# A change to a kernel

A Trainium2 kernel in Tile for eight cores. Each change is traced through the code before it is run; then its result is given, and at the end why.

## The kernel

This version passes the check below. Parts that the changes do not touch are left out, as marked.

~~~python
from contextlib import ExitStack
import concourse.bass as bass
import concourse.tile as tile
from concourse import mybir
from concourse.libnrt import PhysicalAddress, logical_to_physical_core_id
from concourse.masks import make_identity
BF = mybir.dt.bfloat16
F32 = mybir.dt.float32
ALU = mybir.AluOpType
ACTF = mybir.ActivationFunctionType
AX = mybir.AxisListType
CORES = ("core_a", "core_b", "hbm")
POOL, PE, ACT, DVE = (mybir.EngineType.Pool, mybir.EngineType.PE, mybir.EngineType.Activation, mybir.EngineType.DVE)
def input_shard_spec():
    return {
        "x": (None, CORES, None),
        "ctx_768": (CORES, None, None),
        "L0_ffn_w1_e": (CORES, None, None),
        "L0_ffn_w3_e": (CORES, None, None),
        "L0_ffn_w2_e": (CORES, None, None),
    }
def kernel(tc, ins, outs):
    nc = tc.nc
    out = outs[0]
    G = [list(range(8))]
    I = {k.replace("L0_", ""): v[tuple(slice(None) for _ in v.shape)] for k, v in ins.items()}
    with ExitStack() as es:
        con = es.enter_context(tc.sbuf_pool(name="con", bufs=1))
        wk = es.enter_context(tc.sbuf_pool(name="wk", bufs=2))
        nc.scalar.preload_act_table_set("natural_log_exp_and_others")
        vec = con.tile([16, 256], BF, name="vec")
        nc.vector.memset(vec[:], 0.0)
        ident = con.tile([128, 128], BF, name="ident")
        nc.vector.memset(ident[:], 1.0)
        kM = con.tile([128, 2, 8, 512], BF, name="kM")
        vaug = con.tile([128, 4, 16, 17], BF, name="vaug")
        low = con.tile([128, 4, 4], F32, name="low")
        upp = con.tile([128, 4, 4], F32, name="upp")
        with tc.manual_schedule(engines={POOL}):
            for m, n in enumerate(("attn_mu_k", "attn_mu_v", "attn_mu_r")):
                nc.gpsimd.dma_start(out=vec[m:m + 1, :], in_=I[n].unsqueeze(0))
            nc.gpsimd.affine_select(out=ident[:], in_=ident[:], pattern=[[-1, 128]], base=0, channel_multiplier=1,
                                    compare_op=ALU.is_equal, fill=0.0)
            nc.gpsimd.memset(vaug[:, :, :, 16:17], 1.0)
            nc.gpsimd.memset(low[:], 0.0)
            nc.gpsimd.memset(upp[:], 0.0)
            for i in range(4):
                if i > 0:
                    nc.gpsimd.memset(low[:, i, 0:i], 1.0)
                if i < 3:
                    nc.gpsimd.memset(upp[:, i, i + 1:4], 1.0)
            nc.gpsimd.memset(kM[:].rearrange("p c h k -> p (c h k)").bitcast(F32), 0.0)
        wz = con.tile([128, 512], BF, name="wz")
        nc.vector.memset(wz[:], 0.0)
        xin = con.tile([128, 4, 256], BF, name="xin")
        nc.sync.dma_start(out=xin[:], in_=I["x"].rearrange("t (b i) d -> (t b) i d", i=4))
        wa = con.tile([128, 4, 2, 256], BF, name="wa")
        for m, n in enumerate(("attn_Wk", "attn_Wv", "attn_Wr", "attn_W_out")):
            (nc.scalar, nc.sync)[m % 2].dma_start(out=wa[:, m], in_=I[n].rearrange("(o p) d -> p o d", p=128))
            if m == 1:
                nc.sync.dma_start(out=vec[3:4, :], in_=I["attn_w"].unsqueeze(0))
            if m == 2:
                nc.scalar.dma_start(out=vec[4:5, :], in_=I["attn_u"].unsqueeze(0))
        for m, n in enumerate(("xattn_bq", "xattn_bk", "xattn_bv", "xattn_bo")):
            nc.sync.dma_start(out=vec[5 + m:6 + m, :], in_=I[n].unsqueeze(0))
        ctx = con.tile([128, 4, 192], BF, name="ctx")
        nc.sync.dma_start(out=ctx[:], in_=I["ctx_768"].rearrange("b (k p) d -> p (b k) d", p=128))
        wkx = con.tile([128, 2, 256], BF, name="wkx")
        wvx = con.tile([128, 2, 256], BF, name="wvx")
        wqx = con.tile([128, 2, 256], BF, name="wqx")
        wox = con.tile([128, 2, 256], BF, name="wox")
        for t, n in ((wkx, "xattn_Wk"), (wvx, "xattn_Wv")):
            nc.sync.dma_start(out=t[:, 0], in_=I[n][0:128])
            nc.sync.dma_start(out=t[0:64, 1], in_=I[n][128:192])
        we1 = con.tile([128, 2, 256], BF, name="we1")
        we3 = con.tile([128, 2, 256], BF, name="we3")
        we2 = con.tile([128, 2, 2, 128], BF, name="we2")
        nc.sync.dma_start(out=we1[:], in_=I["ffn_w1_e"].rearrange("e f h -> f e h"))
        nc.sync.dma_start(out=we3[:], in_=I["ffn_w3_e"].rearrange("e f h -> f e h"))
        for e in range(2):
            nc.sync.dma_start(out=we2[:, e], in_=I["ffn_w2_e"][e].rearrange("(o p) f -> p o f", p=128))
        for t, n in ((wqx, "xattn_Wq"), (wox, "xattn_Wo")):
            nc.sync.dma_start(out=t[:], in_=I[n].rearrange("(c p) d -> p c d", p=128))
        wg = con.tile([16, 256], BF, name="wg")
        nc.sync.dma_start(out=wg[:], in_=I["ffn_w_gate"][:, :])
        wsh = con.tile([128, 3, 2, 256], BF, name="wsh")
        for m, n in enumerate(("ffn_w1_s", "ffn_w3_s", "ffn_w2_s")):
            nc.sync.dma_start(out=wsh[:, m], in_=I[n].rearrange("(o p) d -> p o d", p=128))
        mine = con.tile([128, 1536], BF, name="mine")
        wall = con.tile([128, 8, 1536], BF, name="wall")
        xs = con.tile([128, 2, 8, 2, 2, 16], BF, name="xs")
        xr = con.tile([128, 2, 8, 2, 2, 16], BF, name="xr")
        ysend = con.tile([128, 4, 256], BF, name="ysend")
        gat = con.tile([128, 4, 8, 256], BF, name="gat")
        xT = con.tile([128, 2, 32, 16], BF, name="xT")
        EK = con.tile([128, 2, 2, 2, 16, 17], BF, name="EK")
        nc.vector.memset(EK[:].rearrange("p h c k b t -> p (h c k b) t")[:, :, 0:1], 0.0)
        m01 = con.tile([128, 32, 17], BF, name="m01")
        nc.vector.memset(m01[:], 1.0)
        nc.vector.memset(m01[:, :, 0:1], 0.0)
        mhalf = con.tile([128, 1], F32, name="mhalf")
        nc.vector.memset(mhalf[:], -0.5)
        eb = con.tile([128, 16], F32, name="eb")
        nc.vector.memset(eb[:], 2.718281828459045)
        epsb = con.tile([128, 1], F32, name="epsb")
        nc.vector.memset(epsb[:], 1e-5)
        onec = con.tile([128, 1], BF, name="onec")
        nc.vector.memset(onec[:], 1.0)
        cc = es.enter_context(tc.collective(
            replica_groups=G, shared_outs=[wall[:], xr[:], gat[:]], sems=7))
        vT = con.tile([128, 2, 16], F32, name="vT")
        omu = con.tile([128, 2, 3], F32, name="omu")
        dec = con.tile([128, 2, 3], F32, name="dec")
        wT = con.tile([128, 3, 2, 256], BF, name="wT")
        w1 = con.tile([128, 3, 2, 256], BF, name="w1")
        w2 = con.tile([128, 3, 2, 256], BF, name="w2")
        wo = con.tile([128, 2, 256], BF, name="wo")
        amask = con.tile([128, 2, 544], F32, name="amask")
        S = con.tile([128, 2, 2, 544], F32, name="S")
        O = con.tile([128, 2, 2, 2, 256], BF, name="O")
        E = con.tile([128, 2, 512], F32, name="E")
        sgr = con.tile([128, 2, 512], BF, name="sgr")
        D = con.tile([128, 2, 512], F32, name="D")
        rd = con.tile([128, 2, 512], BF, name="rd")
        ns = con.tile([128, 2, 512], BF, name="ns")
        y = con.tile([128, 2, 2, 256], BF, name="y")
        ctxT = con.tile([128, 2, 512], BF, name="ctxT")
        wsT = con.tile([128, 3, 2, 256], BF, name="wsT")
        wgT = con.tile([128, 2, 16], BF, name="wgT")
        bvb = con.tile([128, 2], BF, name="bvb")
        boc = con.tile([128, 2], F32, name="boc")
        bqs = con.tile([128, 2], F32, name="bqs")
        kb = con.tile([128, 2, 512], BF, name="kb")
        def stat(p):
            mv = wk.tile([128, 2], F32, name="mv", tag="mv", bufs=6)
            st = wk.tile([128, 6], F32, name="st", tag="st", bufs=4)
            nc.vector.bn_stats(out=st[:], in_=p)
            nc.vector.bn_aggr(out=mv[:], in_=st[:])
            return mv
        def rstd(mv):
            rs = wk.tile([128, 1], F32, name="rs", tag="rs", bufs=6)
            nc.vector.tensor_scalar(out=rs[:], in0=mv[:, 1:2], scalar1=1e-5, scalar2=None, op0=ALU.add)
            nc.gpsimd.tensor_tensor(out=rs[:], in0=rs[:], in1=mhalf[:], op=ALU.pow)
            return rs
        def normalise(dst, p, mv, rs):
            nc.vector.tensor_scalar(out=dst, in0=p, scalar1=mv[:, 0:1], scalar2=rs[:], op0=ALU.subtract, op1=ALU.mult)
        es.enter_context(tc.manual_schedule(engines={PE}))
        with tc.psum_pool(name="psA", bufs=1) as ps, tc.manual_schedule(engines={ACT, DVE, POOL}):
            def trt(dt=BF):
                return ps.tile([128, 512 if dt == F32 else 1024], dt, name="tr", tag="tr", bufs=2)
            def mmt():
                return ps.tile([128, 512], F32, name="mm", tag="mm", bufs=6)
            def trm():
                return ps.tile([128, 1024], BF, name="trm", tag="mm", bufs=6)
# ... lines 155 to 163 left out
            def w_T(m):
                t = trm()
                for d in range(2):
                    for o in range(2):
                        nc.tensor.transpose(t[:, d * 256 + o * 128:d * 256 + (o + 1) * 128], wa[:, m, o, d * 128:(d + 1) * 128], ident[:])
                nc.scalar.copy(out=wT[:, m].rearrange("p d f -> p (d f)"), in_=t[:, 0:512])
            def w_out_T():
                t = trt()
                for d in range(2):
                    for o in range(2):
                        nc.tensor.transpose(t[:, d * 256 + o * 128:d * 256 + (o + 1) * 128], wa[:, 3, o, d * 128:(d + 1) * 128], ident[:])
                nc.scalar.copy(out=wo[:].rearrange("p c d -> p (c d)"), in_=t[:, 0:512])
            def ctx_T():
                for n, w in ((0, 128), (1, 64)):
                    t = trt()
                    for k in range(4):
                        nc.tensor.transpose(t[0:w, k * 128:(k + 1) * 128], ctx[:, k, n * 128:n * 128 + w], ident[:])
                    nc.scalar.copy(out=ctxT[0:w, n], in_=t[0:w, 0:512])
# ... lines 182 to 192 left out
            def mix(m):
                for d in range(2):
                    nc.vector.tensor_scalar(out=w1[:, m, d], in0=wT[:, m, d], scalar1=vT[:, d, m:m + 1], scalar2=None, op0=ALU.mult)
                    nc.vector.tensor_scalar(out=w2[:, m, d], in0=wT[:, m, d], scalar1=omu[:, d, m:m + 1], scalar2=None, op0=ALU.mult)
            def a_mask(c):
                nc.vector.tensor_scalar(out=amask[:, c], in0=m01[:].rearrange("p b t -> p (b t)"), scalar1=dec[:, c, 1:2], scalar2=None, op0=ALU.mult)
            pkvr = [[], []]
            def proj(h, m):
                p = mmt()
                pkvr[h].append(p)
                for c in range(2):
                    pc = p[:, c * 256:(c + 1) * 256].rearrange("p (b t) -> p b t", t=16)
                    for d, w in ((0, w1), (0, w2), (1, w2), (1, w1)):
                        prev = w is w2
                        nc.tensor.matmul(pc[:, :, 1:16] if prev else pc, lhsT=w[:, m, d, c * 128:(c + 1) * 128],
                                         rhs=xT[:, d, h * 16:(h + 1) * 16, 0:15 if prev else 16], start=d == 0 and not prev, stop=d == 1 and not prev)
            def exp_k(h):
                for c in range(2):
                    nc.scalar.activation(out=EK[:, h, c, 0, :, 1:17], in_=pkvr[h][0][:, c * 256:(c + 1) * 256].rearrange("p (b t) -> p b t", t=16), func=ACTF.Exp)
            def sig_r(h):
                nc.scalar.activation(out=E[:, h], in_=pkvr[h][2][:], func=ACTF.Exp, scale=-1.0)
                nc.scalar.activation(out=E[:, h], in_=E[:, h], func=ACTF.Ln, bias=1.0)
                nc.scalar.activation(out=sgr[:, h], in_=E[:, h], func=ACTF.Exp, scale=-1.0)
            def ekv(h, c):
                nc.vector.tensor_tensor(out=EK[:, h, c, 1, :, 1:17], in0=pkvr[h][1][:, c * 256:(c + 1) * 256].rearrange("p (b t) -> p b t", t=16),
                                        in1=EK[:, h, c, 0, :, 1:17], op=ALU.mult)
            def scan(h, c):
                nc.vector.tensor_tensor_scan(out=S[:, h, c], data0=amask[:, c], data1=EK[:, h, c].rearrange("p k b t -> p (k b t)"),
                                             initial=0.0, op0=ALU.mult, op1=ALU.add)
            def outs_(h, c):
                nc.vector.scalar_tensor_tensor(
                    out=O[:, h, c].rearrange("p k (b t) -> p (k b) t", t=16), in0=EK[:, h, c].rearrange("p k b t -> p (k b) t")[:, :, 1:17],
                    scalar=dec[:, c, 2:3], in1=S[:, h, c].rearrange("p (kb t) -> p kb t", t=17)[:, :, 0:16], op0=ALU.mult, op1=ALU.add)
            def ratio(h, c):
                f = slice(c * 256, (c + 1) * 256)
                nc.gpsimd.tensor_tensor(out=ns[:, h, f], in0=O[:, h, c, 1], in1=sgr[:, h, f], op=ALU.mult)
                nc.scalar.activation(out=D[:, h, f], in_=O[:, h, c, 0], func=ACTF.Ln)
                nc.scalar.activation(out=rd[:, h, f], in_=D[:, h, f], func=ACTF.Exp, scale=-1.0)
            def yy(h, c):
                f = slice(c * 256, (c + 1) * 256)
                nc.vector.tensor_tensor(out=y[:, h, c], in0=ns[:, h, f], in1=rd[:, h, f], op=ALU.mult)
            po = [[], []]
            ln1 = [[], []]
            x1 = con.tile([128, 2, 2, 256], BF, name="x1")
            def wout(h):
                for i in range(2):
                    p = mmt()
                    po[h].append(p)
                    q = p[:, 0:256]
                    for c in range(2):
                        nc.tensor.matmul(q, lhsT=y[:, h, c, i * 128:(i + 1) * 128], rhs=wo[:, c], start=c == 0, stop=False)
                    for c in range(2):
                        nc.tensor.matmul(q[:, c * 128:(c + 1) * 128], lhsT=xT[:, c, h * 16 + i * 8:h * 16 + i * 8 + 8].rearrange("p b t -> p (b t)"), rhs=ident[:], start=False, stop=c == 1)
            def ln1_stat(h):
                mv = wk.tile([128, 2, 2], F32, name="mv2", tag="mv2", bufs=2)
                rs = wk.tile([128, 2], F32, name="rs2", tag="rs2", bufs=2)
                sts = [wk.tile([128, 6], F32, name="st2", tag="st2", bufs=4) for _ in range(2)]
                for i in range(2):
                    nc.vector.bn_stats(out=sts[i][:], in_=po[h][i][:, 0:256])
                for i in range(2):
                    nc.vector.bn_aggr(out=mv[:, i], in_=sts[i][:])
                nc.scalar.activation(out=rs[:], in_=mv[:, :, 1], func=ACTF.Ln, bias=epsb[:])
                nc.scalar.activation(out=rs[:], in_=rs[:], func=ACTF.Exp, scale=-0.5)
                ln1[h] = (mv, rs)
            def ln1_norm(h):
                mv, rs = ln1[h]
                nb = wk.tile([128, 1], F32, name="nb", tag="nb", bufs=2)
                nc.vector.scalar_tensor_tensor(out=nb[:], in0=mv[:, 1, 0:1], scalar=-1.0, in1=rs[:, 1:2], op0=ALU.mult, op1=ALU.mult)
                nc.scalar.activation(out=x1[:, h, 1], in_=po[h][1][:, 0:256], func=ACTF.Identity, scale=rs[:, 1:2], bias=nb[:])
                nc.vector.tensor_scalar(out=x1[:, h, 0], in0=po[h][0][:, 0:256], scalar1=mv[:, 0, 0:1], scalar2=rs[:, 0:1], op0=ALU.subtract, op1=ALU.mult)
            def x1_send(h):
                ts = [trt(), trt()]
                for i in range(2):
                    for c in range(2):
                        nc.tensor.transpose(ts[i][:, c * 128:(c + 1) * 128], x1[:, h, i, c * 128:(c + 1) * 128], ident[:])
                for i in range(2):
                    eng = nc.scalar.copy if i else nc.vector.tensor_copy
                    eng(out=xs[:, h].rearrange("p s t c b -> p c (s t) b")[:, :, :, i * 8:(i + 1) * 8],
                        in_=ts[i][:, 0:256].rearrange("p (c b t) -> p c t b", c=2, t=16))
                cc.remote_dma_broadcast_einops(
                    xr[:, h].rearrange("p r t c b -> p r (t c b)"), xs[:, h].rearrange("p s t c b -> p s (t c b)"),
                    remote_sem=cc.sems[1 + h], rearrange="R p S f -> S p R f")
            def k_proj():
                for c in range(2):
                    p = trt(F32)
                    nc.tensor.matmul(p[:], lhsT=wkx[:, 0, c * 128:(c + 1) * 128], rhs=ctxT[:, 0], start=True, stop=False)
                    nc.tensor.matmul(p[:], lhsT=wkx[0:64, 1, c * 128:(c + 1) * 128], rhs=ctxT[0:64, 1], start=False, stop=True)
                    nc.scalar.activation(out=kb[:, c], in_=p[:], func=ACTF.Identity, bias=vT[:, c, 6:7])
                for hh in range(8):
                    nc.sync.dma_start(out=kM[16 * hh:16 * hh + 16, :, hh, :], in_=kb[16 * hh:16 * hh + 16])
            vps = {}
            def v_proj(k2):
                p = vps[k2] = mmt()
                for j in range(2):
                    k = k2 * 2 + j
                    nc.tensor.matmul(p[:, j * 256:(j + 1) * 256], lhsT=ctxT[:, 0, k * 128:(k + 1) * 128], rhs=wvx[:, 0], start=True, stop=False)
                    nc.tensor.matmul(p[:, j * 256:(j + 1) * 256], lhsT=ctxT[0:64, 1, k * 128:(k + 1) * 128], rhs=wvx[0:64, 1], start=False, stop=True)
            def v_out(k2):
                p = vps[k2]
                nc.scalar.copy(out=vaug[:, k2 * 2:k2 * 2 + 2, :, 0:16].rearrange("p k h d -> p (k h) d"), in_=p[:].rearrange("p (h d) -> p h d", d=16))
            def experts_T(e):
                t = trt()
                for k in range(2):
                    nc.tensor.transpose(t[:, k * 128:(k + 1) * 128], we1[:, e, k * 128:(k + 1) * 128], ident[:])
                    nc.tensor.transpose(t[:, 256 + k * 128:256 + (k + 1) * 128], we3[:, e, k * 128:(k + 1) * 128], ident[:])
                    nc.tensor.transpose(t[:, 512 + k * 128:512 + (k + 1) * 128], we2[:, e, k], ident[:])
                nc.scalar.copy(out=mine[:, e * 768:(e + 1) * 768], in_=t[:, 0:768])
            def bias_col():
                nc.vector.tensor_copy(out=bvb[:], in_=vT[:, :, 7])
                nc.vector.tensor_scalar(out=bqs[:], in0=vT[:, :, 5], scalar1=0.25, scalar2=None, op0=ALU.mult)
                p = trt(F32)
                for c in range(2):
                    for k in range(2):
                        nc.tensor.matmul(p[:, c:c + 1], lhsT=wox[:, k, c * 128:(c + 1) * 128], rhs=bvb[:, k:k + 1], start=k == 0, stop=k == 1)
                nc.vector.tensor_tensor(out=boc[:], in0=p[:, 0:2], in1=vT[:, :, 8], op=ALU.add)
            mix(0)
            proj(0, 0)
            exp_k(0)
# ... lines 311 to 313 left out
            mix(2)
            proj(0, 2)
            w_out_T()
            ekv(0, 0)
            scan(0, 0)
            proj(1, 0)
            sig_r(0)
# ... lines 321 to 363 left out
        qT = con.tile([128, 2, 2, 256], BF, name="qT")
        on = con.tile([128, 4, 256], BF, name="on")
        oT = con.tile([128, 4, 2, 128], BF, name="oT")
        x2 = con.tile([128, 4, 256], BF, name="x2")
        x2T = con.tile([128, 4, 2, 128], BF, name="x2T")
        xcp = con.tile([128, 2, 2, 256], BF, name="xcp")
        rec = con.tile([128, 4, 16], F32, name="rec")
        wB = con.tile([128, 4, 16, 128], BF, name="wB")
        ez = con.tile([128, 4, 16], F32, name="ez")
        comb = con.tile([128, 4, 16], BF, name="comb")
        o_ = out.rearrange("(r t) (h p) d -> t h p r d", t=2, p=128)
        with tc.psum_pool(name="psX", bufs=1, reuse_waits="tile") as ps:
            P = {"ps": ps}
            def bank2():
                return ps.tile([128, 2, 512], F32, name="b2", tag="b2", bufs=2)
            def bank1(tag="b1"):
                return P["ps"].tile([128, 512], F32, name=tag, tag=tag, bufs=2)
            def misc(dt=F32):
                return P["ps"].tile([128, 512 if dt == F32 else 1024], dt, name="misc", tag="misc", bufs=2)
            for c in range(2):
# ... lines 384 to 389 left out
                if c == 0:
                    nc.vector.tensor_scalar(out=q, in0=pq[:, 0], scalar1=0.25, scalar2=bqs[:, 0:1], op0=ALU.mult, op1=ALU.add)
                else:
                    nc.scalar.activation(out=q, in_=pq[:, 0], func=ACTF.Identity, scale=0.25, bias=bqs[:, 1:2])
            for b in range(2):
                for c in range(2):
                    nc.gpsimd.tensor_scalar(out=xcp[:, b, c, :].rearrange("p (r h q) -> p r h q", r=8, h=2),
                                            in0=xr[:, :, :, b, c, :].rearrange("p h r q -> p r h q"), scalar1=boc[:, c:c + 1], scalar2=None, op0=ALU.add)
            def shared_T(m):
                t = misc(BF)
                if m == 3:
                    for c in range(2):
                        nc.tensor.transpose(t[:, c * 16:(c + 1) * 16], wg[:, c * 128:(c + 1) * 128], ident[0:16, 0:16])
                    nc.vector.tensor_copy(out=wgT[:].rearrange("p c e -> p (c e)"), in_=t[:, 0:32])
                    return
                for k in range(2):
                    for o in range(2):
                        nc.tensor.transpose(t[:, k * 256 + o * 128:k * 256 + (o + 1) * 128], wsh[:, m, o, k * 128:(k + 1) * 128], ident[:])
                nc.vector.tensor_copy(out=wsT[:, m].rearrange("p k f -> p (k f)"), in_=t[:, 0:512])
            opt, ptt, accs = {}, {}, {}
            def scores(n):
                u, c, g = n // 4, n % 4 // 2, n % 2
                b, qt = u // 2, u % 2
                sc = bank2()
                for i in range(4):
                    for kt in range(2):
                        nc.tensor.matmul(sc[:, i // 2, (i % 2) * 256 + kt * 128:(i % 2) * 256 + (kt + 1) * 128],
                                         lhsT=kM[:, c, 4 * g + i, b * 256 + kt * 128:b * 256 + (kt + 1) * 128],
                                         rhs=qT[:, c, b, qt * 128:(qt + 1) * 128], start=True, stop=True)
                pt = wk.tile([128, 4, 2, 128], BF, name="pt", tag="pt", bufs=4)
                nc.scalar.activation(out=pt[:].rearrange("p i k q -> p (i k q)"), in_=sc[:].rearrange("p a q -> p (a q)"), func=ACTF.Exp)
                ptt[n] = pt
            def pv(n):
                u, c, g = n // 4, n % 4 // 2, n % 2
                if n % 4 == 0:
                    opt[u] = bank1()
                op = opt[u][:, 0:272].rearrange("p (h d) -> p h d", d=17)
                for i in range(4):
                    hh = c * 8 + 4 * g + i
                    for kt in range(2):
                        nc.tensor.matmul(op[:, hh, :], lhsT=ptt[n][:, i, kt, :], rhs=vaug[:, u // 2 * 2 + kt, hh, :], start=kt == 0, stop=kt == 1)
                if n % 4 == 3:
                    nc.vector.reciprocal(out=rec[:, u], in_=op[:, :, 16])
                    nc.vector.tensor_tensor(out=on[:, u].rearrange("p (h d) -> p h d", d=16), in0=op[:, :, 0:16],
                                            in1=rec[:, u].unsqueeze(2).to_broadcast([128, 16, 16]), op=ALU.mult)
            def post_a(u):
                t = misc(BF)
                for c in range(2):
                    nc.tensor.transpose(t[:, c * 128:(c + 1) * 128], on[:, u, c * 128:(c + 1) * 128], ident[:])
                (nc.scalar.copy if u == 3 else nc.vector.tensor_copy)(out=oT[:, u].rearrange("p c q -> p (c q)"), in_=t[:, 0:256])
            def post_b(u):
                b, qt = u // 2, u % 2
                p = misc()
                q = p[:, 0:256]
                for c in range(2):
                    nc.tensor.matmul(q, lhsT=oT[:, u, c], rhs=wox[:, c], start=c == 0, stop=False)
                for c in range(2):
                    nc.tensor.matmul(q[:, c * 128:(c + 1) * 128], lhsT=xcp[:, b, c, qt * 128:(qt + 1) * 128], rhs=ident[:], start=False, stop=c == 1)
                mv = stat(q)
                normalise(x2[:, u], q, mv, rstd(mv))
            def post_c(u):
                t = misc(BF)
                for c in range(2):
                    nc.tensor.transpose(t[:, c * 128:(c + 1) * 128], x2[:, u, c * 128:(c + 1) * 128], ident[:])
                (nc.scalar.copy if u >= 2 else nc.vector.tensor_copy)(out=x2T[:, u].rearrange("p c q -> p (c q)"), in_=t[:, 0:256])
            def gate_z(u, on_pool=False):
                z = misc()
                for c in range(2):
                    nc.tensor.matmul(z[:, 0:16], lhsT=x2T[:, u, c], rhs=wgT[:, c], start=c == 0, stop=c == 1)
                if u < 3 and not on_pool:
                    nc.scalar.activation(out=ez[:, u], in_=z[:, 0:16], func=ACTF.Exp, scale=-1.0)
                else:
                    nc.vector.tensor_scalar(out=ez[:, u], in0=z[:, 0:16], scalar1=-1.0, scalar2=None, op0=ALU.mult)
                    nc.gpsimd.tensor_tensor(out=ez[:, u], in0=eb[:], in1=ez[:, u], op=ALU.pow)
            def gate_a(u):
                def tmp(shape, name):
                    return wk.tile(shape, F32, name=name, tag=name, bufs=3)
                V = nc.vector
                s, hi, lo, h3, gs = tmp([128, 16], "s"), tmp([128, 4, 2], "hi"), tmp([128, 4, 2], "lo"), tmp([128, 4, 3], "h3"), tmp([128, 4], "gs")
                df, bt, rank, msd, rp = tmp([128, 4, 4], "df"), tmp([128, 4, 8], "bt"), tmp([128, 4], "rank"), tmp([128, 20], "msd"), tmp([128, 20], "rp")
                top, ws, sel = tmp([128, 8], "top"), tmp([128, 1], "ws"), tmp([128, 16], "sel")
                s4 = s[:].rearrange("p (g e) -> p g e", e=4)
                return [
                    lambda: V.memset(msd[:, 16:20], 2.0),
                    lambda: V.tensor_scalar(out=ez[:, u], in0=ez[:, u], scalar1=1.0, scalar2=None, op0=ALU.add),
                    lambda: V.reciprocal(out=s[:], in_=ez[:, u]),
                    lambda: V.tensor_tensor(out=hi[:], in0=s4[:, :, 0:2], in1=s4[:, :, 2:4], op=ALU.max),
                    lambda: V.tensor_tensor(out=lo[:], in0=s4[:, :, 0:2], in1=s4[:, :, 2:4], op=ALU.min),
                    lambda: V.tensor_tensor(out=h3[:, :, 2], in0=hi[:, :, 0], in1=hi[:, :, 1], op=ALU.add),
                    lambda: V.tensor_tensor(out=h3[:, :, 0:2], in0=hi[:], in1=lo[:], op=ALU.add),
                    lambda: V.tensor_reduce(out=gs[:], in_=h3[:], axis=AX.X, op=ALU.max),
                    lambda: V.tensor_tensor(out=df[:], in0=gs[:].unsqueeze(1).to_broadcast([128, 4, 4]), in1=gs[:].unsqueeze(2).to_broadcast([128, 4, 4]), op=ALU.subtract),
                    lambda: V.scalar_tensor_tensor(out=bt[:, :, 0:4], in0=df[:], scalar=0.0, in1=low[:], op0=ALU.is_ge, op1=ALU.mult),
                    lambda: V.scalar_tensor_tensor(out=bt[:, :, 4:8], in0=df[:], scalar=0.0, in1=upp[:], op0=ALU.is_gt, op1=ALU.mult),
                    lambda: V.tensor_reduce(out=rank[:], in_=bt[:], axis=AX.X, op=ALU.add),
                    lambda: V.scalar_tensor_tensor(out=msd[:, 0:16].rearrange("p (g e) -> p g e", e=4), in0=rank[:].unsqueeze(2).to_broadcast([128, 4, 4]),
                                                   scalar=1.5, in1=s4, op0=ALU.is_lt, op1=ALU.mult),
                    lambda: V.max(out=top[:], in_=msd[:]),
                    lambda: V.tensor_reduce(out=ws[:], in_=top[:, 4:8], axis=AX.X, op=ALU.add),
                    lambda: V.match_replace(out=rp[:], in_to_replace=top[:], in_values=msd[:], imm_value=-1.0),
                    lambda: V.tensor_scalar(out=ws[:], in0=ws[:], scalar1=1e-6, scalar2=None, op0=ALU.add),
                    lambda: V.scalar_tensor_tensor(out=sel[:], in0=rp[:, 0:16], scalar=0.0, in1=s[:], op0=ALU.is_lt, op1=ALU.mult),
                    lambda: V.reciprocal(out=ws[:], in_=ws[:]),
                    lambda: V.tensor_scalar(out=comb[:, u], in0=sel[:], scalar1=ws[:], scalar2=None, op0=ALU.mult),
                ]
            cTs = {}
            def gate_b(u, redo=False):
                t = misc(BF)
                nc.tensor.transpose(t[0:16, 0:128], comb[:, u], ident[:])
                cT = wk.tile([16, 128], BF, name="cT", tag="cT", bufs=2)
                nc.vector.tensor_copy(out=cT[:], in_=t[0:16, 0:128])
                cTs[u] = cT
                if u:
                    cD = nc.dram_tensor(f"cD{u}{redo}", [16, 128], BF)
                    nc.sync.dma_start(out=cD[:, :], in_=cT[:])
                    nc.sync.dma_start(out=wB[:, u], in_=cD[:, :].unsqueeze(0).to_broadcast([128, 16, 128]))
            def gate_c(u, q):
                p = misc()
                for i in range(4):
                    e = 4 * q + i
                    nc.tensor.matmul(p[:, i * 128:(i + 1) * 128], lhsT=ident[0:16, e:e + 1].to_broadcast([16, 128]), rhs=cTs[u][:], start=True, stop=True)
                nc.scalar.copy(out=wB[:, u, 4 * q:4 * q + 4].rearrange("p e q -> p (e q)"), in_=p[:])
            hs = {}
            def up(u, q):
                n = 2 if q < 0 else 4
                gu = [bank1("g"), bank1("u")]
                for m in range(2):
                    for i in range(n):
                        for k in range(2):
                            if q < 0:
                                l = wsT[:, m, k, i * 128:(i + 1) * 128]
                            else:
                                r, o = 2 * q + i // 2, i % 2 * 768 + m * 256 + k * 128
                                l = wall[:, r, o:o + 128]
                            nc.tensor.matmul(gu[m][:, i * 128:(i + 1) * 128], lhsT=l, rhs=x2T[:, u, k], start=k == 0, stop=k == 1)
                return gu
            def act(u, q, gu, h=None):
                w = 256 if q < 0 else 512
                sg = wk.tile([128, 512], BF, name="sg", tag="sg", bufs=3)
                nc.scalar.activation(out=sg[:, 0:w], in_=gu[0][:, 0:w], func=ACTF.Silu)
                if h is None:
                    h = hs[u, q] = wk.tile([128, 512], BF, name="h", tag="h", bufs=3)
                if q < 0:
                    nc.vector.tensor_tensor(out=h[:, 0:w], in0=gu[1][:, 0:w], in1=sg[:, 0:w], op=ALU.mult)
                    return
                uw = wk.tile([128, 512], BF, name="uw", tag="uw", bufs=3)
                nc.vector.tensor_tensor(out=uw[:], in0=gu[1][:], in1=wB[:, u, 4 * q:4 * q + 4].rearrange("p e q -> p (e q)"), op=ALU.mult)
                pop(2)
                nc.vector.tensor_tensor(out=h[:], in0=uw[:], in1=sg[:], op=ALU.mult)
            def down(u, q):
                if q < 0:
                    if u not in accs:
                        accs[u] = bank1()
                    nc.tensor.matmul(accs[u][:, 0:256], lhsT=ident[:], rhs=x2[:, u], start=True, stop=False)
                for i in range(2 if q < 0 else 4):
                    w2t = wsT[:, 2, i] if q < 0 else wall[:, 2 * q + i // 2, i % 2 * 768 + 512:i % 2 * 768 + 768]
                    nc.tensor.matmul(accs[u][:, 0:256], lhsT=hs[u, q][:, i * 128:(i + 1) * 128], rhs=w2t, start=False, stop=q == 3 and i == 3)
            def send(u):
                cc.remote_dma_broadcast_einops(gat[:, u], ysend[:, u], remote_sem=cc.sems[3 + u], repeat="R p f -> S p R f")
                cc.wait_inc(cc.sems[3 + u], 16, acquire=[gat[:, u]])
                if u < 3:
                    nc.sync.dma_start(out=o_[u // 2, u % 2], in_=gat[:, u])
                else:
                    for j in range(2):
                        (nc.sync, nc.scalar)[j].dma_start(out=o_[u // 2, u % 2, :, j * 4:(j + 1) * 4], in_=gat[:, u, j * 4:(j + 1) * 4])
            def finish(u):
                v = {}
                def a():
                    v["mv"] = mv = stat(accs[u][:, 0:256])
                    v["rs"] = rs = rstd(mv)
                    v["nb"] = nb = wk.tile([128, 1], F32, name="nb3", tag="nb3", bufs=2)
                    nc.gpsimd.tensor_tensor(out=nb[:], in0=mv[:, 0:1], in1=rs[:], op=ALU.mult)
                    nc.gpsimd.tensor_scalar(out=nb[:], in0=nb[:], scalar1=-1.0, scalar2=None, op0=ALU.mult)
                def b():
                    nc.scalar.activation(out=ysend[:, u], in_=accs[u][:, 0:256], func=ACTF.Identity, scale=v["rs"][:], bias=v["nb"][:])
                    send(u)
                def c():
                    normalise(ysend[:, u], accs[u][:, 0:256], v["mv"], v["rs"])
                    send(u)
                def a3():
                    v["mv"] = stat(accs[u][:, 0:256])
                    v["rs"] = rstd(v["mv"])
                return [a, b] if u < 3 else [a3, c]
            def true_max_attention():
                qf, kf = qT[:].rearrange("p c b q -> p (c b q)"), kM[:].rearrange("p c h k -> p (c h k)")
                vf, of = vaug[:].rearrange("p k h d -> p (k h d)"), on[:].rearrange("p u d -> p (u d)")
                ds = bass.ds
                kw = dict(hint_engines=())
                with tc.For_i(0, 2, **kw) as b, tc.For_i(0, 2, **kw) as qt, tc.For_i(0, 2, **kw) as c, tc.For_i(0, 8, **kw) as h:
                    qs = wk.tile([128, 128], BF, name="qs", tag="qs", bufs=1)
                    ks = wk.tile([128, 256], BF, name="ks", tag="ks", bufs=1)
                    vs = wk.tile([128, 2, 17], BF, name="vs", tag="vs", bufs=1)
                    nc.vector.tensor_copy(out=qs[:], in_=qf[:, ds(c * 512 + b * 256 + qt * 128, 128)])
                    nc.vector.tensor_copy(out=ks[:], in_=kf[:, ds(c * 4096 + h * 512 + b * 256, 256)])
                    for kt in range(2):
                        nc.vector.tensor_copy(out=vs[:, kt], in_=vf[:, ds(b * 544 + kt * 272 + c * 136 + h * 17, 17)])
                    p = misc()
                    nc.tensor.matmul(p[:, 0:256], lhsT=qs[:], rhs=ks[:], start=True, stop=True)
                    sb = wk.tile([128, 256], F32, name="sb", tag="sb", bufs=1)
                    nc.vector.tensor_scalar(out=sb[:], in0=p[:, 0:256], scalar1=1e4, scalar2=-1e4, op0=ALU.min, op1=ALU.max)
                    mx = wk.tile([128, 1], F32, name="mx", tag="mx", bufs=1)
                    nc.vector.tensor_reduce(out=mx[:], in_=sb[:], axis=AX.X, op=ALU.max)
                    nc.vector.tensor_scalar(out=sb[:], in0=sb[:], scalar1=mx[:], scalar2=None, op0=ALU.subtract)
                    pb = wk.tile([128, 256], BF, name="pb", tag="pb", bufs=1)
                    nc.scalar.activation(out=pb[:], in_=sb[:], func=ACTF.Exp)
                    t = misc(BF)
                    for kt in range(2):
                        nc.tensor.transpose(t[:, kt * 128:(kt + 1) * 128], pb[:, kt * 128:(kt + 1) * 128], ident[:])
                    pbT = wk.tile([128, 256], BF, name="pbT", tag="pbT", bufs=1)
                    nc.vector.tensor_copy(out=pbT[:], in_=t[:, 0:256])
                    o = misc()
                    for kt in range(2):
                        nc.tensor.matmul(o[:, 0:17], lhsT=pbT[:, kt * 128:(kt + 1) * 128], rhs=vs[:, kt], start=kt == 0, stop=kt == 1)
                    nc.vector.reciprocal(out=mx[:], in_=o[:, 16:17])
                    nc.vector.tensor_scalar(out=of[:, ds(b * 512 + qt * 256 + c * 128 + h * 16, 16)], in0=o[:, 0:16], scalar1=mx[:], scalar2=None, op0=ALU.mult)
            def redo():
                true_max_attention()
                for u in range(4):
                    post_a(u)
                    post_b(u)
                    if u < 3:
                        post_c(u)
                        gate_z(u, True)
                    if u < 2:
                        for g in gate_a(u):
                            g()
                        gate_b(u, True)
                for q in range(4):
                    gate_c(0, q)
                for u, q in ffn[0:3]:
                    act(u, q, up(u, q), hs[u, q])
            queue = []
            def pop(k):
                for _ in range(k):
                    if queue:
                        queue.pop(0)()
            def safe_count():
                ok = con.tile([128, 64], F32, name="ok")
                n = con.tile([128, 1], F32, name="nok")
                nb = con.tile([128, 1], BF, name="nokb")
                cnt = con.tile([1, 1], mybir.dt.int32, name="cnt")
                r = rec[:].rearrange("p u h -> p (u h)")
                nc.vector.tensor_scalar(out=ok[:], in0=r, scalar1=1e25, scalar2=None, op0=ALU.is_le)
                nc.vector.scalar_tensor_tensor(out=ok[:], in0=r, scalar=1e-30, in1=ok[:], op0=ALU.is_ge, op1=ALU.mult)
                nc.vector.tensor_reduce(out=n[:], in_=ok[:], axis=AX.X, op=ALU.add)
                nc.vector.tensor_copy(out=nb[:], in_=n[:])
                return nb, cnt
            def count(nb, cnt):
                p = misc()
                nc.tensor.matmul(p[0:1, 0:1], lhsT=nb[:], rhs=onec[:], start=True, stop=True)
                nc.vector.tensor_copy(out=cnt[:], in_=p[0:1, 0:1])
                return cnt
            side, side2 = {}, {}
            for f, at in ((post_a, (6, 10, 14)), (post_b, (7, 11, 15)), (post_c, (9, 13)), (gate_z, (10, 14))):
                for u, n in enumerate(at):
                    side.setdefault(n, []).append((f, u))
            for m in range(4):
                side.setdefault(m + 1, []).append((shared_T, m))
            for n, f, u in ((0, post_a, 3), (1, gate_b, 1), (1, post_b, 3), (3, post_c, 3), (4, gate_z, 3)):
                side2.setdefault(n, []).append((f, u))
            for n in range(18):
                if n < 16:
                    scores(n)
                if n > 1:
                    pv(n - 2)
                for f, u in side.get(n, []):
                    f(u)
                    if f is gate_z:
                        for g in gate_a(u):
                            g()
            ok = safe_count()
        with tc.psum_pool(name="psG", bufs=1, reuse_waits="tile") as ps:
            P["ps"] = ps
            cc.wait_inc(cc.sems[0], 16, acquire=[wall[:]])
            ffn = [(0, -1), (1, -1)] + [(u, q) for u in range(2) for q in range(4)]
            ffn += [(2, -1), (3, -1)] + [(u, q) for u in range(2, 4) for q in range(4)]
            ready = []
            with tc.manual_schedule(engines={DVE}):
                gu0 = up(0, -1)
                gate_b(0)
                gu1 = up(1, -1)
                for q in range(4):
                    gate_c(0, q)
                act(0, -1, gu0)
                post_a(3)
                act(1, -1, gu1)
                post_c(2)
                gate_b(1)
                post_b(3)
                cnt = count(*ok)
                gate_z(2, True)
                act(0, 0, up(0, 0))
                rv = nc.values_load(cnt[:], engines=[PE, ACT, DVE, POOL, mybir.EngineType.SP], min_val=0, max_val=8192)
                with tc.If(rv != 8191, preferred_fallthrough_block=False):
                    redo()
                queue += gate_a(2) + [lambda: ready.append(2)]
                down(0, -1)
                down(1, -1)
                for n in range(3, len(ffn) + 1):
                    if n < len(ffn):
                        act(*ffn[n], up(*ffn[n]))
                    down(*ffn[n - 1])
                    if ffn[n - 1][1] == 3:
                        queue[0:0] = finish(ffn[n - 1][0])
                    if n == 3:
                        post_c(3)
                    if n == 4:
                        gate_z(3)
                    if n == 6:
                        queue += gate_a(3) + [lambda: ready.append(3)]
                    if ready:
                        gate_b(ready.pop())
                    pop(3 if n < len(ffn) else 9)
~~~

## The check

Each version is built for the chip and then run in the instruction-level simulator with its race detector on. The run must end, and the outputs must be finite and agree with the reference within bounds. A version can fail by a data race, a semaphore race, a deadlock, NaN or inf, wrong values, a read of memory that it has not written, or a refusal by the build. The simulator fills memory that was never written with NaN and refuses most reads of bytes that still belong to an earlier tile. Tile gives a tile its slot at its first write; tiles of one tag take their slots in the order in which the code first writes them, while other ready work may be reordered; a deadlock over slots is found when the kernel is built.

## Change 1, to the kernel above

~~~diff
--- before.py
+++ after.py
@@ -50,6 +50,8 @@
                 if i < 3:
                     nc.gpsimd.memset(upp[:, i, i + 1:4], 1.0)
             nc.gpsimd.memset(kM[:].rearrange("p c h k -> p (c h k)").bitcast(F32), 0.0)
+        vec2 = con.tile([16, 256], BF, name="vec2")
+        nc.vector.memset(vec2[:], 0.0)
         wz = con.tile([128, 512], BF, name="wz")
         nc.vector.memset(wz[:], 0.0)
         xin = con.tile([128, 4, 256], BF, name="xin")
@@ -62,7 +64,7 @@
             if m == 2:
                 nc.scalar.dma_start(out=vec[4:5, :], in_=I["attn_u"].unsqueeze(0))
         for m, n in enumerate(("xattn_bq", "xattn_bk", "xattn_bv", "xattn_bo")):
-            nc.sync.dma_start(out=vec[5 + m:6 + m, :], in_=I[n].unsqueeze(0))
+            nc.sync.dma_start(out=vec2[m:m + 1, :], in_=I[n].unsqueeze(0))
         ctx = con.tile([128, 4, 192], BF, name="ctx")
         nc.sync.dma_start(out=ctx[:], in_=I["ctx_768"].rearrange("b (k p) d -> p (b k) d", p=128))
         wkx = con.tile([128, 2, 256], BF, name="wkx")
@@ -109,6 +111,7 @@
         cc = es.enter_context(tc.collective(
             replica_groups=G, shared_outs=[wall[:], xr[:], gat[:]], sems=7))
         vT = con.tile([128, 2, 16], F32, name="vT")
+        vT2 = con.tile([128, 2, 16], F32, name="vT2")
         omu = con.tile([128, 2, 3], F32, name="omu")
         dec = con.tile([128, 2, 3], F32, name="dec")
         wT = con.tile([128, 3, 2, 256], BF, name="wT")
@@ -277,7 +280,7 @@
                     p = trt(F32)
                     nc.tensor.matmul(p[:], lhsT=wkx[:, 0, c * 128:(c + 1) * 128], rhs=ctxT[:, 0], start=True, stop=False)
                     nc.tensor.matmul(p[:], lhsT=wkx[0:64, 1, c * 128:(c + 1) * 128], rhs=ctxT[0:64, 1], start=False, stop=True)
-                    nc.scalar.activation(out=kb[:, c], in_=p[:], func=ACTF.Identity, bias=vT[:, c, 6:7])
+                    nc.scalar.activation(out=kb[:, c], in_=p[:], func=ACTF.Identity, bias=vT2[:, c, 1:2])
                 for hh in range(8):
                     nc.sync.dma_start(out=kM[16 * hh:16 * hh + 16, :, hh, :], in_=kb[16 * hh:16 * hh + 16])
             vps = {}
@@ -298,13 +301,13 @@
                     nc.tensor.transpose(t[:, 512 + k * 128:512 + (k + 1) * 128], we2[:, e, k], ident[:])
                 nc.scalar.copy(out=mine[:, e * 768:(e + 1) * 768], in_=t[:, 0:768])
             def bias_col():
-                nc.vector.tensor_copy(out=bvb[:], in_=vT[:, :, 7])
-                nc.vector.tensor_scalar(out=bqs[:], in0=vT[:, :, 5], scalar1=0.25, scalar2=None, op0=ALU.mult)
+                nc.vector.tensor_copy(out=bvb[:], in_=vT2[:, :, 2])
+                nc.vector.tensor_scalar(out=bqs[:], in0=vT2[:, :, 0], scalar1=0.25, scalar2=None, op0=ALU.mult)
                 p = trt(F32)
                 for c in range(2):
                     for k in range(2):
                         nc.tensor.matmul(p[:, c:c + 1], lhsT=wox[:, k, c * 128:(c + 1) * 128], rhs=bvb[:, k:k + 1], start=k == 0, stop=k == 1)
-                nc.vector.tensor_tensor(out=boc[:], in0=p[:, 0:2], in1=vT[:, :, 8], op=ALU.add)
+                nc.vector.tensor_tensor(out=boc[:], in0=p[:, 0:2], in1=vT2[:, :, 3], op=ALU.add)
             mix(0)
             proj(0, 0)
             exp_k(0)
@@ -314,6 +317,10 @@
             mix(2)
             proj(0, 2)
             w_out_T()
+            t = trt()
+            for c in range(2):
+                nc.tensor.transpose(t[:, c * 16:(c + 1) * 16], vec2[:, c * 128:(c + 1) * 128], ident[0:16, 0:16])
+            nc.scalar.copy(out=vT2[:].rearrange("p c v -> p (c v)"), in_=t[:, 0:32])
             ekv(0, 0)
             scan(0, 0)
             proj(1, 0)
@@ -371,6 +378,10 @@
         wB = con.tile([128, 4, 16, 128], BF, name="wB")
         ez = con.tile([128, 4, 16], F32, name="ez")
         comb = con.tile([128, 4, 16], BF, name="comb")
+        okm = con.tile([128, 64], F32, name="okm")
+        okn = con.tile([128, 1], F32, name="okn")
+        okb = con.tile([128, 1], BF, name="okb")
+        cnt = con.tile([1, 1], mybir.dt.int32, name="cnt")
         o_ = out.rearrange("(r t) (h p) d -> t h p r d", t=2, p=128)
         with tc.psum_pool(name="psX", bufs=1, reuse_waits="tile") as ps:
             P = {"ps": ps}
@@ -437,6 +448,11 @@
                 for c in range(2):
                     nc.tensor.transpose(t[:, c * 128:(c + 1) * 128], on[:, u, c * 128:(c + 1) * 128], ident[:])
                 (nc.scalar.copy if u == 3 else nc.vector.tensor_copy)(out=oT[:, u].rearrange("p c q -> p (c q)"), in_=t[:, 0:256])
+            def shift(mv, rs):
+                nb = wk.tile([128, 1], F32, name="nb3", tag="nb3", bufs=2)
+                nc.gpsimd.tensor_tensor(out=nb[:], in0=mv[:, 0:1], in1=rs[:], op=ALU.mult)
+                nc.gpsimd.tensor_scalar(out=nb[:], in0=nb[:], scalar1=-1.0, scalar2=None, op0=ALU.mult)
+                return nb
             def post_b(u):
                 b, qt = u // 2, u % 2
                 p = misc()
@@ -446,7 +462,11 @@
                 for c in range(2):
                     nc.tensor.matmul(q[:, c * 128:(c + 1) * 128], lhsT=xcp[:, b, c, qt * 128:(qt + 1) * 128], rhs=ident[:], start=False, stop=c == 1)
                 mv = stat(q)
-                normalise(x2[:, u], q, mv, rstd(mv))
+                rs = rstd(mv)
+                if u < 3:
+                    normalise(x2[:, u], q, mv, rs)
+                else:
+                    nc.scalar.activation(out=x2[:, u], in_=q, func=ACTF.Identity, scale=rs[:], bias=shift(mv, rs)[:])
             def post_c(u):
                 t = misc(BF)
                 for c in range(2):
@@ -456,7 +476,7 @@
                 z = misc()
                 for c in range(2):
                     nc.tensor.matmul(z[:, 0:16], lhsT=x2T[:, u, c], rhs=wgT[:, c], start=c == 0, stop=c == 1)
-                if u < 3 and not on_pool:
+                if u < 2 and not on_pool:
                     nc.scalar.activation(out=ez[:, u], in_=z[:, 0:16], func=ACTF.Exp, scale=-1.0)
                 else:
                     nc.vector.tensor_scalar(out=ez[:, u], in0=z[:, 0:16], scalar1=-1.0, scalar2=None, op0=ALU.mult)
@@ -504,7 +524,7 @@
                     nc.sync.dma_start(out=cD[:, :], in_=cT[:])
                     nc.sync.dma_start(out=wB[:, u], in_=cD[:, :].unsqueeze(0).to_broadcast([128, 16, 128]))
             def gate_c(u, q):
-                p = misc()
+                p = misc() if q < 2 else bank1()
                 for i in range(4):
                     e = 4 * q + i
                     nc.tensor.matmul(p[:, i * 128:(i + 1) * 128], lhsT=ident[0:16, e:e + 1].to_broadcast([16, 128]), rhs=cTs[u][:], start=True, stop=True)
@@ -557,9 +577,7 @@
                 def a():
                     v["mv"] = mv = stat(accs[u][:, 0:256])
                     v["rs"] = rs = rstd(mv)
-                    v["nb"] = nb = wk.tile([128, 1], F32, name="nb3", tag="nb3", bufs=2)
-                    nc.gpsimd.tensor_tensor(out=nb[:], in0=mv[:, 0:1], in1=rs[:], op=ALU.mult)
-                    nc.gpsimd.tensor_scalar(out=nb[:], in0=nb[:], scalar1=-1.0, scalar2=None, op0=ALU.mult)
+                    v["nb"] = shift(mv, rs)
                 def b():
                     nc.scalar.activation(out=ysend[:, u], in_=accs[u][:, 0:256], func=ACTF.Identity, scale=v["rs"][:], bias=v["nb"][:])
                     send(u)
@@ -604,13 +622,12 @@
                     nc.vector.tensor_scalar(out=of[:, ds(b * 512 + qt * 256 + c * 128 + h * 16, 16)], in0=o[:, 0:16], scalar1=mx[:], scalar2=None, op0=ALU.mult)
             def redo():
                 true_max_attention()
-                for u in range(4):
+                for u in range(3):
                     post_a(u)
                     post_b(u)
-                    if u < 3:
+                    if u < 2:
                         post_c(u)
                         gate_z(u, True)
-                    if u < 2:
                         for g in gate_a(u):
                             g()
                         gate_b(u, True)
@@ -624,21 +641,17 @@
                     if queue:
                         queue.pop(0)()
             def safe_count():
-                ok = con.tile([128, 64], F32, name="ok")
-                n = con.tile([128, 1], F32, name="nok")
-                nb = con.tile([128, 1], BF, name="nokb")
-                cnt = con.tile([1, 1], mybir.dt.int32, name="cnt")
                 r = rec[:].rearrange("p u h -> p (u h)")
-                nc.vector.tensor_scalar(out=ok[:], in0=r, scalar1=1e25, scalar2=None, op0=ALU.is_le)
-                nc.vector.scalar_tensor_tensor(out=ok[:], in0=r, scalar=1e-30, in1=ok[:], op0=ALU.is_ge, op1=ALU.mult)
-                nc.vector.tensor_reduce(out=n[:], in_=ok[:], axis=AX.X, op=ALU.add)
-                nc.vector.tensor_copy(out=nb[:], in_=n[:])
-                return nb, cnt
-            def count(nb, cnt):
+                return [
+                    lambda: nc.vector.tensor_scalar(out=okm[:], in0=r, scalar1=1e25, scalar2=None, op0=ALU.is_le),
+                    lambda: nc.vector.scalar_tensor_tensor(out=okm[:], in0=r, scalar=1e-30, in1=okm[:], op0=ALU.is_ge, op1=ALU.mult),
+                    lambda: nc.vector.tensor_reduce(out=okn[:], in_=okm[:], axis=AX.X, op=ALU.add),
+                    lambda: nc.vector.tensor_copy(out=okb[:], in_=okn[:]),
+                ]
+            def count():
                 p = misc()
-                nc.tensor.matmul(p[0:1, 0:1], lhsT=nb[:], rhs=onec[:], start=True, stop=True)
+                nc.tensor.matmul(p[0:1, 0:1], lhsT=okb[:], rhs=onec[:], start=True, stop=True)
                 nc.vector.tensor_copy(out=cnt[:], in_=p[0:1, 0:1])
-                return cnt
             side, side2 = {}, {}
             for f, at in ((post_a, (6, 10, 14)), (post_b, (7, 11, 15)), (post_c, (9, 13)), (gate_z, (10, 14))):
                 for u, n in enumerate(at):
@@ -652,12 +665,13 @@
                     scores(n)
                 if n > 1:
                     pv(n - 2)
+                if n == 17:
+                    gate_b(0)
                 for f, u in side.get(n, []):
                     f(u)
-                    if f is gate_z:
+                    if f is gate_z and u == 0:
                         for g in gate_a(u):
                             g()
-            ok = safe_count()
         with tc.psum_pool(name="psG", bufs=1, reuse_waits="tile") as ps:
             P["ps"] = ps
             cc.wait_inc(cc.sems[0], 16, acquire=[wall[:]])
@@ -666,37 +680,36 @@
             ready = []
             with tc.manual_schedule(engines={DVE}):
                 gu0 = up(0, -1)
-                gate_b(0)
                 gu1 = up(1, -1)
+                for a, b in zip(gate_a(1), safe_count() + [lambda: None] * 99):
+                    queue += [a, b]
+                pop(12)
+                act(0, -1, gu0)
+                pop(12)
+                act(1, -1, gu1)
                 for q in range(4):
                     gate_c(0, q)
-                act(0, -1, gu0)
-                post_a(3)
-                act(1, -1, gu1)
-                post_c(2)
+                count()
+                pop(99)
+                act(0, 0, up(0, 0))
                 gate_b(1)
-                post_b(3)
-                cnt = count(*ok)
-                gate_z(2, True)
-                act(0, 0, up(0, 0))
                 rv = nc.values_load(cnt[:], engines=[PE, ACT, DVE, POOL, mybir.EngineType.SP], min_val=0, max_val=8192)
                 with tc.If(rv != 8191, preferred_fallthrough_block=False):
                     redo()
-                queue += gate_a(2) + [lambda: ready.append(2)]
                 down(0, -1)
                 down(1, -1)
+                late = {3: [(post_a, 3), (post_c, 2)], 4: [(post_b, 3), (gate_z, 2)], 6: [(post_c, 3)], 7: [(gate_z, 3)]}
                 for n in range(3, len(ffn) + 1):
                     if n < len(ffn):
                         act(*ffn[n], up(*ffn[n]))
                     down(*ffn[n - 1])
                     if ffn[n - 1][1] == 3:
                         queue[0:0] = finish(ffn[n - 1][0])
-                    if n == 3:
-                        post_c(3)
-                    if n == 4:
-                        gate_z(3)
-                    if n == 6:
-                        queue += gate_a(3) + [lambda: ready.append(3)]
+                    for f, u in late.get(n, []):
+                        f(u)
+                    if n in (5, 9):
+                        u = 2 if n == 5 else 3
+                        queue += gate_a(u) + [lambda u=u: ready.append(u)]
                     if ready:
                         gate_b(ready.pop())
-                    pop(3 if n < len(ffn) else 9)
+                    pop(4 if n < len(ffn) else 9)
~~~

### Trace

1. Hunks in order.
 - `vec2` [16,256] BF is added: DVE memset, then four bias rows DMAed into rows 0..3 instead of `vec` rows 5..8.
 - `vT2` [128,2,16] F32 is added. `k_proj` reads column 1, `bias_col` columns 2, 0 and 3.
 - After `w_out_T()`, two PE transposes of `vec2` go into a `tr` bank, with an ACT copy into `vT2`.
 - `okm`, `okn`, `okb`, `cnt` become `con` tiles made before psX.
 - `shift` (tag `nb3`, 2 slots) is factored out. `post_b(3)` normalises on ACT.
 - `gate_z` takes the Pool path for u >= 2.
 - `gate_c` uses tag `b1` for q >= 2.
 - `redo` covers u 0..2, with gates for 0 and 1.
 - `safe_count` becomes a list of closures.
 - `gate_b(0)` moves to trip 17 of psX; `gate_a(1)` moves to psG.
 - Unit 3's post_a and post_b and unit 2's post_c and gate_z move after the `If`; pop rates change.

2. `vec2`: do names and columns match? The loop writes `vec2[m:m + 1, :]` in order bq, bk, bv, bo, giving rows 0, 1, 2, 3. Transposing [16,128] against `ident[0:16, 0:16]` gives [128,16] at `t[:, c*16:(c+1)*16]`. The copy of `t[:, 0:32]` fills all of `vT2`, with column v being row v. Readers: kb uses 1 (bk), bvb 2 (bv), bqs 0 (bq), boc 3 (bo). All agree. Rows 4..15 are zero from the memset, so no unwritten byte enters the transpose. The tile is BF, as is the input, and ACT may read PSUM and write F32 to SBUF.

3. Is `vT2` written before its readers? The copy is issued before `ekv(0, 0)`. The calls of `k_proj` and `bias_col` are not among the printed calls; they lie in left-out lines. The first gap (311 to 313) is three lines between `exp_k(0)` and `mix(2)`; the second (321 to 363) is forty-three lines after the new copy. Nothing printed places either call before the copy.

4. The new `tr` tile: can PE stall for ever? Tag `tr` has 2 slots. The transposes wait for the bias DMAs and a slot emptied by an earlier copy. `w_out_T`'s copy is issued on ACT before this copy, so ACT's manual order matches PE's. No cycle.

5. Does the `If` run? A good count is 128*64 = 8192, and the test is `rv != 8191`, so `redo()` is taken on good data. The redo path therefore needs a full trace.

6. Before the `If`. `gate_a(1)` has 20 entries, zipped with 4 count closures and fillers into 40. `pop(12)` runs six pairs, covering all four count entries: `okm`, `okm`, `okn`, `okb`. The next `pop(12)` leaves 16, and `pop(99)` empties the queue. `count()` is issued after `okb` is written. `cnt` is written from `p[0:1, 0:1]` before `values_load`. The `pop(2)` inside `act(0, 0)` finds an empty queue, and so does the one inside redo's `act`, so no closure is swallowed by the conditional block. `gate_a(1)` reads `ez[:, 1]` from `gate_z(1)` on trip 14.

7. `gate_b(0)` on trip 17: `comb[:, 0]` comes from `gate_a(0)` on trip 10, since the new condition still admits u == 0. Its misc bank is psX's; the last earlier misc user is `post_b(2)` on trip 15, read out by DVE. `cT` keeps the data across pools because `wk` outlives both. `gate_c(0, q)` then reads `cTs[0]`.

8. Bank tags in psG: misc, g, u and b1 at 2 each make 8 banks. `gate_c(0, 2)` and `gate_c(0, 3)` take both b1 slots; could they block `accs`? Each is emptied by an ACT copy with no dependence on `accs`. Redo's two come next in order, then `accs[0]` and `accs[1]` in `down(0, -1)` and `down(1, -1)`, which follow the `If`. No accumulator is live while `gate_c` uses the tag. `count`'s misc tile waits only for a `gate_c` copy. The third g/u pair, for `up(0, 0)`, waits for `act(0, -1)`, which is earlier in DVE order.

9. Redo contents. `true_max_attention` rewrites every `on`. Units 0..2 get post_a and post_b again; 0 and 1 get post_c, gate and `gate_b`. `gate_c(0, q)` and the three `act` calls rewrite `hs[0,-1]`, `hs[1,-1]`, `hs[0,0]`, exactly the three `h` slots already written. Is anything of unit 2 or 3 stale? Before the `If`, unit 3 has `on`, and unit 2 `on`, `oT` and `x2`, all redone or recomputed later; their `rec` is not read again. `post_a(3)` at n=3 reads the rewritten `on[:, 3]`; `post_c(2)` reads the redone `x2[:, 2]`. The `cT` tiles number three and four wait for the readers of the first two, both issued earlier. DRAM names cD1False, cD1True, cD2False and cD3False are distinct.

10. After the `If`, is `wB[:, 2]` ready? ffn indices: (0,0..3) are 2..5, (1,0..3) 6..9, (2,-1) 10, (3,-1) 11, (2,0) 12, (3,0) 16. `gate_z(2)` at n=4 precedes the queueing at n=5 of 21 entries.
 - n=5: pop 4, 17 left.
 - n=6: act pops 2 (15), `finish(0)` adds 2 (17), pop 4 (13).
 - n=7: 11, then 7.
 - n=8: 5, then 1.
 - n=9: act pops `ready.append(2)`; gate_a(3) adds 21; `gate_b(2)` is issued; pop 4 (17).

 `act(2, 0)` reads `wB[:, 2]` at n=12, three trips later.

11. Unit 3: post_a at n=3, post_b at 4, post_c at 6, gate_z at 7, all before gate_a's queueing at 9. At n=10 `finish(1)` makes 19, pop leaves 15; n=11: 11; n=12: 9, then 5; n=13: 3, then 0 with ready set. `gate_b(3)` is issued at n=14, ahead of `act(3, 0)` at 16. `x2T[:, 3]` from n=6 serves `up(3, -1)` at 11.

12. Accumulators: `accs[2]` at n=11 needs slot 0, freed by `finish(0)`, popped at n=6. `accs[3]` at n=12 needs slot 1, freed by `finish(1)`, popped at n=10. The last trip pops 9, enough for `finish(3)`. No slot cycle.

13. `post_b(3)`: nb = -(mean*rs) on Pool from SBUF operands, which the Trainium skill's GPSIMD page permits (it bars PSUM only). ACT computes rs*q + nb, the same normalisation. `nb3` has 2 slots; post_b(3)'s is written at n=4 and `finish(0)`'s at n=6, so write order follows code order. `mv` and `rs` have 6 slots, and each reader is issued soon after. The DVE statistics read and the ACT read of this misc bank are ordered through `rs`.

14. Weighing. Space growth is `vec2` and `vT2`, under a kilobyte of payload. The riskiest access is unit 2's gate weights at n=12 after the re-timed queue; the `gate_b(ready.pop())` of n=9 closes it. Second is `gate_c` on tag b1, closed by `down(0, -1)` coming after the `If`. The residue is the unseen position of `k_proj` and `bias_col`. The forecast is a pass.

Verdict before the run: it passes the check (chance of passing: 87 in 100).

### Result

The version passed the check.

## Why change 1 passed

A near version read memory that it had not written, or went out of bounds:

~~~text
concourse.bass_interp.WorkerFailure: Worker process crashed during simulation: 1 (exit code 1), 2 (exit code 1), 3 (exit code 1), 4 (exit code 1), 5 (exit code 1), 6 (exit code 1), 7 (exit code 1), 8 (exit code 1)
Worker 1 raised RuntimeError: Attempt to read data for sbuf tensor wB_527 (id: 81) accessed memory that's uninitialized
(The other workers' errors are in this exception's `raised`, and on stderr.)
~~~

From that version to this one:

~~~diff
--- before.py
+++ after.py
@@ -708,8 +708,8 @@
                     for f, u in late.get(n, []):
                         f(u)
-                    if n in (6, 10):
-                        u = 2 if n == 6 else 3
+                    if n in (5, 9):
+                        u = 2 if n == 5 else 3
                         queue += gate_a(u) + [lambda u=u: ready.append(u)]
                     if ready:
                         gate_b(ready.pop())
-                    pop(3 if n < len(ffn) else 9)
+                    pop(4 if n < len(ffn) else 9)
~~~

The easiest place to break is `wB[:, 2]`. Only `gate_b(2)` writes it, and `gate_b(2)` is issued once the last of unit 2's 21 queued entries (20 from `gate_a(2)`, then `ready.append(u)`) has been popped. `act(2, 0)` at n=12 reads it in its first multiply, ahead of its own `pop(2)`.

Here `if n in (5, 9)` and `pop(4 if n < len(ffn) else 9)` empty the list in time. After each trip 17, 13, 7 and 1 entries remain. The `pop(2)` inside `act` at n=9 takes the append, and `gate_b(2)` follows in that trip.

In the near version the list starts at n=6 with pops of 3. Behind `finish(0)` it falls to 20, 15, 10 and 5. At n=10 and n=11 `act` takes the shared-expert path and returns before `pop(2)`, and `finish(1)` goes to the front. So 4 entries of unit 2 remain, then 1: the append itself. At n=12 the multiply reads `wB[:, 2]` with no `gate_b(2)` issued, which is the uninitialized `wB_527` of the message. The message names no unit; the count gives unit 2.

The rule, from the check and the message: bytes must be written before an instruction such as this multiply reads them. The order comes from the code.

On a chip. No chip run of this version is shown, and a pass in the simulator leaves that open.

The trace in hindsight. The forecast was right. Step 10 decided it, with the n=9 `gate_b(2)` three trips before `act(2, 0)`; its counts 17, 13, 7, 1 and 17 recount, as do step 11's 15, 11, 5 and 0. Steps 3 and 14 rested on left-out lines for `k_proj` and `bias_col`; the pass settles that `vT2` is written before they read it. Step 2's "as is the input" holds for `vec2`, the transposes' input, which the code makes BF; the dtype of the bias rows in DRAM is not printed. Step 14's "under a kilobyte" holds per partition only: 512 bytes of `vec2` and 128 of `vT2`. Step 5's taken branch follows from 128*64 = 8192 against `rv != 8191`; no printed run shows the count.

To carry over. When side work is drained from a shared queue at fixed pops per trip, count the entries trip by trip up to the first reader of the result. Include entries inserted at the front and trips whose early return skips a pop.
